# A change to a kernel

A Trainium2 kernel in raw Bass. Each change is traced through the code before it is run; then its result is given, and at the end why.

## The inputs

From the reference program:

~~~python
kernel_name = 'mk_macaron_d1_jaxref_r8_d968ab'
_drawn_inputs = setup_inputs
def setup_inputs(seed: int=0):
    np.random.seed(seed)
    _w = jnp.asarray
    def _L0_attn_setup():
        import jax, jax.numpy as jnp
        import numpy as np
        D_MODEL = 128
        N_HEADS = 4
        N_KV_HEADS = 2
        HEAD_DIM = D_MODEL // N_HEADS
        N_REP = N_HEADS // N_KV_HEADS
        EPS_RMS = 1e-06
        EPS_NORM = 1e-12
        def _rmsnorm(x, w):
            var = jnp.mean(jnp.square(x), axis=-1, keepdims=True)
            return x * jax.lax.rsqrt(var + EPS_RMS) * w
        def _l2norm(x):
            n = jnp.sqrt(jnp.sum(jnp.square(x), axis=-1, keepdims=True))
            return x / jnp.maximum(n, EPS_NORM)
        key = jax.random.key(seed)
        ks = jax.random.split(key, 8)
        B, L = (2, 512)
        s = 0.02
        return {'x': jax.random.normal(ks[0], (B, L, D_MODEL), dtype=jnp.float32), 'norm_w': jnp.ones((D_MODEL,), dtype=jnp.float32), 'Wq': jax.random.normal(ks[1], (D_MODEL, N_HEADS * HEAD_DIM), dtype=jnp.float32) * s, 'Wk': jax.random.normal(ks[2], (D_MODEL, N_KV_HEADS * HEAD_DIM), dtype=jnp.float32) * s, 'Wv': jax.random.normal(ks[3], (D_MODEL, N_KV_HEADS * HEAD_DIM), dtype=jnp.float32) * s, 'Wo': jax.random.normal(ks[4], (N_HEADS * HEAD_DIM, D_MODEL), dtype=jnp.float32) * s, 'gate': jnp.asarray(0.1, dtype=jnp.float32), 'log_temperature': jnp.asarray(np.log(10.0), dtype=jnp.float32)}
    _L0_attn_in = _L0_attn_setup()
    def _L0_ffn_setup():
        import jax, jax.numpy as jnp
        import numpy as np
        DIM = 128
        HIDDEN = 384
        SCALE = 1.0 / 127.0
        def _dequant(w_int, dtype):
            return w_int.astype(dtype) * jnp.asarray(SCALE, dtype)
        key = jax.random.key(seed)
        k_x, k_g, k_u, k_d = jax.random.split(key, 4)
        x = jax.random.normal(k_x, (4, 256, DIM), dtype=jnp.float32)
        w_gate = jax.random.randint(k_g, (HIDDEN, DIM), -127, 128, dtype=jnp.int32)
        w_up = jax.random.randint(k_u, (HIDDEN, DIM), -127, 128, dtype=jnp.int32)
        w_down = jax.random.randint(k_d, (DIM, HIDDEN), -127, 128, dtype=jnp.int32)
        return {'x': x, 'w_gate': w_gate, 'w_up': w_up, 'w_down': w_down}
    _L0_ffn_in = _L0_ffn_setup()
    _d = {'L0_attn_x': _L0_attn_in['x'], 'L0_attn_norm_w': _L0_attn_in['norm_w'], 'L0_attn_Wq': _L0_attn_in['Wq'], 'L0_attn_Wk': _L0_attn_in['Wk'], 'L0_attn_Wv': _L0_attn_in['Wv'], 'L0_attn_Wo': _L0_attn_in['Wo'], 'L0_attn_gate': _L0_attn_in['gate'], 'L0_attn_log_temperature': _L0_attn_in['log_temperature'], 'L0_ffn_w_gate': _L0_ffn_in['w_gate'], 'L0_ffn_w_up': _L0_ffn_in['w_up'], 'L0_ffn_w_down': _L0_ffn_in['w_down']}
    _x0 = _d['L0_attn_x']
    _d['L0_attn_x'] = jax.random.normal(jax.random.fold_in(jax.random.key(seed), 1), (8, 1024, 128), dtype=_x0.dtype)
    del _x0
    return _d
def setup_inputs(seed=0):
    import zlib
    import numpy as np
    out = dict(_drawn_inputs(seed))
    spreads = {'L0_attn_norm_w': (1.0, 0.6)}
    factors = {'L0_attn_Wq': 64.0, 'L0_attn_Wk': 64.0, 'L0_attn_Wv': 64.0, 'L0_attn_Wo': 64.0}
    for name, (base, spread) in spreads.items():
        noise = np.random.default_rng([zlib.crc32(name.encode()), seed]).standard_normal(out[name].shape)
        drawn = base * np.exp(spread * noise) if base else spread * noise
        out[name] = jnp.asarray(drawn.astype(out[name].dtype))
    for name, factor in factors.items():
        out[name] = (out[name] * factor).astype(out[name].dtype)
    return out
~~~

## The kernel

This version passes the check below. Parts that the changes do not touch are left out, as marked.

~~~python
import concourse.bass as bass
from concourse import mybir
from contextlib import ExitStack
dt = mybir.dt
ALU = mybir.AluOpType
ACT = mybir.ActivationFunctionType
AXX = mybir.AxisListType.X
def macaron_kernel(nc, x, norm_w, wq, wk, wv, wo, gate, log_temp, w_gate, w_up, w_down, out):
    f32, f16, bf16, i32 = dt.float32, dt.float16, dt.bfloat16, dt.int32
    P = 128
    B, L, D = x.shape
    HID = w_gate.shape[0]
# ... lines 13 to 20 left out
    NC = NT // TPC
    TPB = L // P
# ... lines 23 to 30 left out
    with ctx:
        def sb(name, shape, d=f32):
            return ctx.enter_context(nc.sbuf_tensor(name, shape, d))
        def sem(name):
            return ctx.enter_context(nc.semaphore(name))
# ... lines 36 to 51 left out
        NQKV = DQ + 2 * DK
# ... lines 53 to 88 left out
        AN = [sb(f"AN{i}", [P, TPC, P]) for i in range(2)]
        AS = [sb(f"AS{i}", [P, 2, TPC, P], f16) for i in range(2)]
# ... lines 91 to 105 left out
        V = [sb(f"V{i}", [P, TPB, NQKV]) for i in range(2)]
# ... lines 107 to 126 left out
        s_xin = [sem(f"s_xin{i}") for i in range(len(loads))]
        s_w = [sem(f"s_w{i}") for i in range(3)]
        s_lt, s_gate_in = sem("s_lt"), sem("s_gate_in")
        s_low, s_wtl = sem("s_low"), sem("s_wtl")
        (s_cast, s_wo_in, s_one, s_wready, s_wprep, s_wt, s_wpe, s_kact, s_const, s_hot) = [sem("s_" + n) for n in (
            "cast", "wo_in", "one", "wready", "wprep", "wt", "wpe", "kact", "const", "hot")]
        (s_stat, s_rstd, s_xn, s_xh, s_xl, s_gate, s_up, s_silu, s_h, s_hh, s_hl, s_dn,
         s_res, s_out, s_wd) = [sem("s_" + n) for n in (
            "stat", "rstd", "xn", "xh", "xl", "gate", "up", "silu", "h", "hh", "hl", "dn",
            "res", "out", "wd")]
        (a_stat, a_rstd, a_coef, a_xn, a_y, a_xh, a_xl, a_sq, a_ss, a_inv, a_qn, a_hi, a_h2, a_lo, a_full,
         a_free, a_cp, a_s, a_exp, a_pv, a_pvc, a_rd, a_on, a_oh, a_ol, a_mx, a_last) = [sem("a_" + n) for n in (
# ... lines 139 to 145 stand in the diff
            lo, hi = w_parts[r]
            return w_bank[r].bitcast(f16).rearrange("p (j n) -> p j n", n=P)[:, 0:hi - lo, :]
        block = ctx.enter_context(nc.Block())
        def drive(eng, step, n, head, tail):
            for i in range(head):
                step(i, i)
            with eng.Fori(0, (n - head - tail) // 2) as it:
                for u in range(2):
# ... lines 154 to 162 stand in the diff
                    if 0 <= k + off < NC and (op, k + off) not in early:
                        op(k + off, c + off)
            def single(i):
                step(i, i)
                if i in after:
                    after[i]()
            if not loop:
                for i in range(-hi, NC - lo):
                    single(i)
                return
            for i in range(-hi, first):
                single(i)
            with eng.Fori(0, (last - first) // 2) as it:
                for u in range(2):
                    step(first + u, it * 2 + (first + u))
            for i in range(last, NC - lo):
                single(i)
# ... lines 180 to 186 left out
        def o_norm(e, m, first=False):
            e.wait_ge(a_pvc, 2 * m + 2)
            if not first:
                e.wait_ge(a_ol, m)
            e.reciprocal(RD[:, :], PVS[:, 1, :]).then_inc(a_rd, 1)
            e.wait_ge(a_rd, m + 1)
            e.tensor_tensor(ON[:, :], PVS[:, 0, :], RD[:, :], ALU.mult).then_inc(a_on, 1)
        def last_pv_out(e):
            e.wait_ge(a_pv, B * NG)
            e.wait_ge(a_on, 2 * B - 1)
# ... lines 197 to 202 left out
        def last_split(e):
# ... lines 204 to 207 left out
            e.tensor_tensor(OL[:, :], ON[:, :], OH[:, :], ALU.subtract).then_inc(a_ol, 1)
# ... lines 209 to 219 left out
        def o_lo(e, m):
            e.wait_ge(a_oh, m + 1)
            e.tensor_tensor(OL[:, :], ON[:, :], OH[:, :], ALU.subtract).then_inc(a_ol, 1)
# ... lines 223 to 231 left out
        def ffn_dve(e, ph, only=None, after={}, between={}):
            def stats(k, c):
                if ph == 0:
                    loaded(e, c)
                g = c + NC * ph
                if g:
                    e.wait_ge(s_stat, 2 * g)
                for t in range(TPC):
                    i = e.bn_stats(bns[:, t, :], tile(c, t))
                i.then_inc(s_stat, 1)
            def aggregate(k, c):
# ... lines 243 to 248 left out
            def moments(k, c):
                stats(k, c)
                aggregate(k, c)
            def hidden(k, c):
# ... lines 253 to 255 left out
                if k >= 2 or ph:
                    e.wait_ge(s_dn, g - 1)
                e.scalar_tensor_tensor(H[k % 2][:, :, :], SG[:, :, :], k_isilu[:, 0:1], U,
                                       ALU.mult, ALU.mult).then_inc(s_h, 1)
            def residual(k, c):
# ... lines 261 to 267 left out
            def residual_of(c, dn, lo=0, hi=TPC):
                e.wait_ge(s_dn, c + NC * ph + 1)
                x_ = tiles(c)[:, lo:hi, :]
                e.scalar_tensor_tensor(x_, dn[:, lo:hi, :], k_ffn[:, 0:1], x_, ALU.mult, ALU.add).then_inc(s_res, 1)
            def amid(k, c):
# ... lines 273 to 285 left out
            def last_wo_out(k, c):
                if ph and k == 8:
                    e.wait_ge(a_last, 1)
                    e.scalar_tensor_tensor(tiles(2 * B - 1), XP.rearrange("p (t d) -> p t d", t=TPC),
                                           k_wo[:, 0:1], tiles(2 * B - 1), ALU.mult, ALU.add)\
                        .then_inc(a_last, 1)
            def x_lo(k, c):
                e.wait_ge(s_xl, c)
                e.wait_ge(s_xh, c + 1)
# ... lines 295 to 307 stand in the diff
            def rstd(k, c, n=2):
                g = c + NC * ph
# ... lines 310 to 328 left out
            def x_hi(k, c):
                g = c + NC * ph
                e.wait_ge(s_xn, g + 1)
                e.wait_ge(d_f[k % 2], (g - k % 2) * 8)
                e.tensor_copy(XS[k % 2][:, 0, :, :], XN[k % 2][:, :, :]).then_inc(s_xh, 1)
            def x_lo(k, c):
                e.wait_ge(s_xh, c + NC * ph + 1)
                if not ph and k == 2:
                    e.wait_ge(s_xl, 2)
                e.tensor_tensor(XS[k % 2][:, 1, :, :], XN[k % 2][:, :, :], XS[k % 2][:, 0, :, :],
                                ALU.subtract).then_inc(s_xl, 1)
            def h_lo(k, c):
# ... lines 341 to 343 left out
                e.tensor_tensor(HL[k % 2][:, :], hidden_16(k), HH[k % 2][:, :], ALU.subtract)\
                    .then_inc(s_hl, 1)
            def amid(k, c):
                if k in between:
                    between[k]()
            if only is not None:
                ops = dict(rstd=rstd, rstd_first=rstd_first, x_hi=x_hi, x_lo=x_lo)
                for name, c in only:
                    ops[name](c, c)
                return
            early = [(rstd_pair, 0), (x_lo, 0), (x_lo, 1)]
# ... lines 355 to 361 stand in the diff
                if k >= 2 or ph:
                    e.wait_ge(s_xl, g - 1)
                for t in range(TPC):
                    i = e.activation(XN[k % 2][:, t, :], tile(c, t), ACT.Identity,
                                     bias=NB[:, c, t:t + 1], scale=RS[:, c, t:t + 1])
                i.then_inc(s_xn, 1)
            def x_hi(k, c):
                g = c + NC * ph
                e.wait_ge(s_xn, g + 1)
                if k >= 2 or ph:
                    e.wait_ge(d_f[k % 2], (g - k % 2) * 8)
                if ph and k == 3:
                    e.wait_ge(s_xl, g)
                e.activation(XS[k % 2][:, 0, :, :], XN[k % 2][:, :, :], ACT.Copy).then_inc(s_xh, 1)
            def silu(k, c):
# ... lines 377 to 381 left out
            def h_hi(k, c):
# ... lines 383 to 386 left out
            def amid(k, c):
                if k in between:
                    between[k]()
            if only is not None:
                ops = dict(normalise=normalise, x_hi=x_hi, silu=silu)
                for name, c in only:
                    ops[name](c, c)
                return
# ... lines 395 to 403 stand in the diff
                for j in range(NJ):
                    bank_free(j)
                    for a, (wp, xp) in enumerate(passes):
# ... lines 407 to 409 left out
            def gate_(k, c):
# ... lines 411 to 418 left out
                if ph and k == 0:
                    e.wait_ge(a_exp, 2 * NG * B)
                products(k, 0, G).then_inc(s_gate, 1)
            def up(k, c):
# ... lines 423 to 427 left out
                def sums_copied(j):
                    if ph and k == 0 and j:
                        e.wait_ge(a_pvc, 4 * B - 2 + j)
                products(k, 1, U, sums_copied).then_inc(s_up, 1)
                if ph and k == NC - 1:
                    down_of(k - 2, c - 2)
# ... lines 434 to 441 stand in the diff
                if ph and k == NC - 2:
                    e.wait_ge(a_last, 2)
                elif ph and k == NC - 1:
                    e.wait_ge(s_res, g - 1)
                elif k >= 1 or ph:
                    e.wait_ge(s_res, g)
                dn = XP.rearrange("p (t d) -> p t d", t=TPC) if ph and k == NC - 2 else DN
                if ph == 0 and k == 0:
                    e.wait_ge(s_wtl, 1)
# ... lines 451 to 460 stand in the diff
                        e.wait_ge(s_hl, g + 1)
                    elif not wp:
                        e.wait_ge(s_hh, g + 1)
                    for t, j in split:
                        o = j * CH + t * P - CUT
# ... lines 466 to 472 stand in the diff
                        e.wait_ge(a_ol, 2 * B)
                    i = project(e, XP, (k - 4,))
# ... lines 475 to 486 stand in the diff
                    i_ = e.matmul(dst[:, t * P:(t + 1) * P], o_[:, t * P:(t + 1) * P],
# ... lines 488 to 490 left out
        NG = len(groups)
# ... lines 492 to 498 stand in the diff
            return [("m", half, h, t, kb) for h in range(NH) for t in range(TPC)
                    for kb in range(half + 1)]
        def bank_uses(shift):
            def planned(us):
                return [v for u in us
                        for v in ([u] if u[0] != "rows" else row_uses(u[1]) if shift else [])]
            def uses_in(k, g):
                us = MOVED.get(g, USES.get(g, [])) if k == 0 else USES.get(g, [])
                if k == B - 1 and g >= NG - 2:
                    us = USES[10] if g == NG - 1 else []
                return planned([u for u in us if not (u[0] != "wo" and k == B - 1)
# ... lines 510 to 523 left out
            def at_batch(s, k, b, v):
                return v if k is None or isinstance(b, int) else v + (b - k) * PER[s]
            def await_full(e, k, b, u):
                n = USE[k, u][0]
                e.wait_ge(a_full, at_batch(a_full, k, b, n + 1))
                return home(n)
# ... lines 530 to 532 left out
            return uses_in, await_full, await_read, seq, USE, home
# ... lines 534 to 540 stand in the diff
                n = width(g)
                G = b * NG + g
                if k * NG + g >= 1:
                    e.wait_ge(a_exp, 2 * G + hp - 1)
                if hp == 0 and i == 0:
                    e.wait_ge((d_u if shift else d_t)[qc], b * 16 + 16)
                diag = i >= TPC * qc
                for h in range(2):
                    o = SCORES[hp][:, h, 0:n]
                    i_ = e.matmul(o, QKT[k % 2][:, i // TPC, NH + hp, i % TPC * P:(i % TPC + 1) * P],
                                  QKT[k % 2][:, qc, 2 * hp + h, CH - n:CH], start=True, stop=True)
# ... lines 552 to 576 left out
            def use(k, b, u):
# ... lines 578 to 580 left out
                if n == 0:
                    e.wait_ge(a_fac, 13)
                if 1 <= n < 4:
                    e.wait_ge(a_cp, n)
# ... lines 585 to 590 left out
                if u[0] == "qkv":
                    half = u[1]
                    e.wait_ge(d_x[half], rb * 16 + 16)
# ... lines 594 to 614 left out
            if first is not None:
                use(None, None, ("qkv",) + first)
                return
            early = [u for k, u in seq if k is None and u[0] != "qkv" and u[:2] != ("m", 1)]
            late = [u for k, u in seq if k is None and u[0] != "qkv" and u not in early]
# ... lines 620 to 625 stand in the diff
            def keep_running(n):
                for _ in range(n):
# ... lines 628 to 638 stand in the diff
                        scores(k, b, g + 1, 0)
                        scores(k, b, g + 1, 1)
                    elif k + 1 < B:
                        scores(k + 1, b + 1, 0, 0)
                        scores(k + 1, b + 1, 0, 1)
                    else:
                        head()
                    weigh(k, b, g)
# ... lines 647 to 653 stand in the diff
            drive(e, step, B, 1, 3)
        def projections_read(e, shift):
            await_read = bank_uses(shift)[2]
            for i in (1, 0):
                await_read(e, B - 1, B - 1, ("wo", i))
        def att_act(e, shift, first=None):
            _, await_full, await_read, _, _, _ = bank_uses(shift)
            def exps(k, b, g):
                n = width(g)
                G = b * NG + g
                for hp in range(2):
                    e.wait_ge(a_s, 2 * G + hp + 1)
# ... lines 666 to 669 left out
            def x_hi(m, half):
                e.wait_ge(a_xn, m + 1)
                if m is not half:
                    e.wait_ge(d_x[half], (m - half) * 8)
                e.activation(AS[half][:, 0, :, :], AN[half][:, :, :], ACT.Copy).then_inc(a_xh, 1)
# ... lines 675 to 678 left out
            def v_out(kk, m, k, b, half, c):
                src = await_full(e, k, b, ("qkv", half, c))
                t0 = half * TPC + 2 * c
                e.activation(V[kk % 2][:, t0:t0 + 2, :], src.rearrange("p (t n) -> p t n", t=2),
                             ACT.Copy).then_inc(a_cp, 1)
            def squares(kk, m, k, b, half):
                await_read(e, k, b, ("qkv", half, 1))
# ... lines 686 to 690 left out
            def stack_hi(m, half):
                e.wait_ge(a_qn, m + 1)
                if not (isinstance(m, int) and m < 2):
                    e.wait_ge((d_u if shift else d_t)[half], (m - half) * 8)
# ... lines 695 to 713 left out
            def step(k, b):
                m0 = 2 * (b + 1)
                for g in range(NG):
# ... lines 717 to 722 left out
                    elif k + 1 < B:
# ... lines 724 to 728 left out
                    if k == B - 1 and g in HEAD:
                        ffn_act(e, 1, [("normalise", HEAD[g])])
# ... lines 731 to 743 stand in the diff
        def att_pool(e, first=None):
            def rstds(m, q):
                rstds_a(m, q)
                rstds_b(m, q)
            def rstds_a(m, q):
                e.wait_ge(a_stat, 2 * m + 2)
                if not (isinstance(m, int) and m < 4):
# ... lines 751 to 757 left out
            def rstds_b(m, q):
                e.wait_ge(a_coef, 5 * m - 7)
                e.tensor_tensor(RMS[q], RMS[q], nhalf[:, 0, :], ALU.pow).then_inc(a_rstd, 1)
                e.tensor_tensor(A1[q], rv[q], one[:, :], ALU.add).then_inc(a_coef, 1)
# ... lines 762 to 773 stand in the diff
                                ALU.subtract).then_inc(a_xl, 1)
            def stack_lo(m, half):
                e.wait_ge(a_hi, m + 1)
                qn = QN[half].rearrange("p t h d -> p h t d")
                e.tensor_tensor(ST[half][:, 0:NH, :, 2, :], qn[:, 0:NH, :, :],
                                ST[half][:, 0:NH, :, 0, :], ALU.subtract)
# ... lines 780 to 792 stand in the diff
                later = k + 2 < B
                q = 2 * (k % 2)
                if later:
                    rstds(m0 + 2, q)
                if k >= 1:
                    o_lo(e, b * 2 - 1)
                if not nxt:
                    ffn_pool(e, 1, [("rstd", 0), ("x_hi", 0), ("x_lo", 0), ("rstd", 2),
                                    ("x_hi", 1), ("x_lo", 1)])
# ... lines 802 to 813 left out
        def att_dve(e, shift, first=None):
            _, await_full, await_read, _, _, _ = bank_uses(shift)
            def stats(m, c, q):
                if isinstance(m, int) and m < 4:
                    e.wait_ge(s_res, m + 1)
                elif not (isinstance(m, int) and m < 6):
                    e.wait_ge(a_coef, 5 * m - 25)
                if not (isinstance(m, int) and m < 1):
                    e.wait_ge(a_stat, 2 * m)
                for t in range(TPC):
                    i = e.bn_stats(abns[:, t, :], tile(c, t))
                i.then_inc(a_stat, 1)
                e.wait_ge(a_stat, 2 * m + 1)
                e.memset(bridge[:, :], 0.0)
                for t in range(TPC):
                    i = e.bn_aggr(AMV[q][:, t, :], abns[:, t, :])
                i.then_inc(a_stat, 1)
            def normalise(m, c, q, part=(0, TPC)):
                if isinstance(m, int) and m < 2:
# ... lines 833 to 839 stand in the diff
                if part[1] == TPC:
                    i.then_inc(a_xn, 1)
            def add_norm(m, c, q):
                if isinstance(m, int) and m < 2:
                    e.wait_ge(a_fac, 13)
                else:
                    e.wait_ge(a_coef, 5 * m - 5)
                e.wait_ge(a_xn, m + 1)
                for t in range(TPC):
                    i = e.tensor_scalar(tile(c, t), tile(c, t), A1[q][:, t:t + 1], B1[q][:, t:t + 1],
                                        ALU.mult, ALU.subtract)
                i.then_inc(a_y, 1)
            def sums(m, half):
                e.wait_ge(a_sq, m + 1)
                e.tensor_reduce(SS[half][:, :, :], SQ[:, :, :].rearrange("p t (h d) -> p t h d", d=HD),
                                AXX, ALU.add).then_inc(a_ss, 1)
                e.wait_ge(a_ss, 2 * m + 1)
                e.tensor_scalar(SS[half][:, :, :], SS[half][:, :, :], 1.0 / (QSCALE * QSCALE), k_lim[:, 0:1],
                                ALU.mult, ALU.max).then_inc(a_ss, 1)
# ... lines 859 to 869 left out
            def norms(n, ss, lo, hi, rounds=(0, 3)):
                e.wait_ge(a_ss, ss)
                root(a_inv, n, SS2[:, lo:hi, :, :], R2[:, lo:hi, :, :], RT[:, lo:hi, :, :], rounds)
            def first_factors(part):
# ... lines 874 to 876 left out
                if part == 0:
                    e.wait_ge(a_stat, 4)
                    e.wait_ge(s_wtl, 3)
                    e.tensor_scalar(V1[:, 0, :, :], var, LN_EPS, None, ALU.add).then_inc(a_fac, 1)
                    e.wait_ge(a_fac, 1)
                    e.tensor_copy(FV[:, 0, :, :], V1[:, 0, :, :])
                    e.scalar_tensor_tensor(FV[:, 1, :, :], V1[:, 0, :, :], RMS_EPS, var, ALU.mult, ALU.add)\
                        .then_inc(a_fac, 1)
                    e.wait_ge(a_fac, 2)
# ... lines 886 to 890 left out
                e.wait_ge(a_fac, 12)
                e.tensor_copy(RF4[:, :, 0:2, :], Y)
                e.tensor_scalar(A4[:, 0:2, :], Y[:, 0, :, :], 1.0, None, ALU.add)
                e.tensor_tensor(B4[:, 0:2, :], Y[:, 0, :, :], mean, ALU.mult).then_inc(a_fac, 1)
            def unit(kk, done, m, half):
                e.wait_ge(a_inv, done)
                if not (isinstance(m, int) and m < 2):
                    e.wait_ge(a_lo, m - 1)
                t0 = half * TPC
                e.tensor_tensor(
                    QN[half][:, :, :, :],
# ... lines 902 to 907 stand in the diff
                    .then_inc(a_hi, 1)
            def stack_hi2(m, half):
                e.wait_ge(a_hi, m + 1)
                if shift and not (isinstance(m, int) and m < 2):
# ... lines 912 to 914 left out
            def rows(m, k, b, half):
                if not shift:
                    return
                for _, h, t, kb in [u[1:] for u in row_uses(half)]:
                    src = await_full(e, k, b, ("m", half, h, t, kb))
                    e.tensor_reduce(MX[:, kb, t, h:h + 1], src[:, 0:CH if kb < half else (t + 1) * P],
                                    AXX, ALU.max).then_inc(a_free, 1)
                await_read(e, k, b, ("m", half, NH - 1, TPC - 1, half))
                e.tensor_tensor(MN[:, :, :], MX[:, 0, :, :], MX[:, half, :, :], ALU.max)\
                    .then_inc(a_mx, 1)
                e.wait_ge(a_mx, 3 * m + 1)
                st = [ST[half][:, 0:NH, :, 3, i].rearrange("p h t -> p t h") for i in range(2)]
                e.tensor_scalar(st[0], MN[:, :, :], -1.0, None, ALU.mult).then_inc(a_mx, 1)
                e.wait_ge(a_mx, 3 * m + 2)
                e.scalar_tensor_tensor(st[1], MN[:, :, :], -1.0, st[0], ALU.mult, ALU.subtract)\
                    .then_inc(a_mx, 1)
            def wo_out(k, b, u, c):
                src = await_full(e, k, b, u).rearrange("p (t d) -> p t d", t=TPC)
                e.scalar_tensor_tensor(tiles(c), src, k_wo[:, 0:1], tiles(c), ALU.mult, ALU.add)\
# ... lines 934 to 971 stand in the diff
                later = k + 2 < B
                q = 2 * (k % 2)
                if later:
                    stats(m0 + 2, m0 + 2, q)
                if k >= 1:
                    o_norm(e, b * 2 - 1)
                if not nxt:
# ... lines 979 to 984 stand in the diff
                    norms(10 * b + 20, 4 * b + 8, 0, 2)
                if k >= 1:
                    wo_out(k, b, ("wo", 1), b * 2 - 1)
# ... lines 988 to 995 stand in the diff
                if k >= 1:
                    o_norm(e, b * 2)
                if later:
                    normalise(m0 + 2, m0 + 2, q)
                    normalise(m0 + 3, m0 + 3, q + 1)
                if nxt:
                    rows(m0, k, b, 0)
                if not nxt:
# ... lines 1004 to 1009 stand in the diff
                if nxt:
                    rows(m0 + 1, k, b, 1)
            drive(e, step, B, 1, 3)
            last_pv_out(e)
            wo_out(B - 1, B - 1, ("wo", 0), 2 * B - 2)
# ... lines 1015 to 1024 left out
        def turn_ffn(e, ph, c):
# ... lines 1026 to 1028 left out
                e.wait_ge(s_up, g - 1)
            e.dma_start(XT[c % 2].rearrange("p s (t n) -> p (s t) n", n=P),
# ... lines 1031 to 1037 stand in the diff
                        AS[m % 2].rearrange("p s t n -> p (s t) n"), transpose=True)\
                .then_inc(d_x[m % 2], 16)
        def turn(e, shift):
            def stack(m, heads, done):
# ... lines 1042 to 1061 left out
        def _(e):
# ... lines 1063 to 1069 left out
            for c in range(NC):
                if 2 + c < len(loads):
                    lo, hi = loads[2 + c]
# ... lines 1073 to 1080 stand in the diff
                e.dma_start(ot[:, c * TPC:(c + 1) * TPC, :], X[:, c * TPC:(c + 1) * TPC, :])\
                    .then_inc(s_out, 16)
# ... lines 1083 to 1094 left out
        def _(e):
# ... lines 1096 to 1114 left out
            ffn_pool(e, 0, [("rstd_first", 0), ("x_lo", 0), ("rstd_first", 1)])
            def down_weights():
                e.wait_ge(s_wtl, 3)
                e.tensor_tensor(WD[:, :, :], WT[:, 0, 2 * NJ:2 * NJ + NW, :],
                                WT[:, 1, 2 * NJ:2 * NJ + NW, :], ALU.add).then_inc(s_wd, 1)
# ... lines 1120 to 1129 stand in the diff
        def _(e):
            e.dma_start(normw[:, :], norm_w.rearrange("(p a) -> p a", a=1)).then_inc(s_wo_in, 16)
# ... lines 1132 to 1136 left out
            e.dma_start(gate_t[:, :], bass.AP(gate.tensor, 0, on_all)).then_inc(s_gate_in, 16)
# ... lines 1138 to 1145 left out
            def weights_out(r):
                e.wait_ge(s_wpe, 3 + r)
                lo, hi = w_parts[r]
                e.activation(w16[:, lo:hi, :], w_part(r), ACT.Copy).then_inc(s_wt, 1)
            weights_out(0)
            ffn_act(e, 0, [("normalise", 1), ("x_hi", 1)])
            weights_out(1)
            e.wait_ge(s_wready, 1)
            ffn_act(e, 0, [("silu", 0)])
            hot = is_hot(e)
# ... lines 1156 to 1164 stand in the diff
                ffn_act(e, 1, [("silu", 0)])
                ffn_act(e, 1, None, {0: lambda: ffn_act(e, 1, [("silu", 1)])})
# ... lines 1167 to 1170 left out
        def _(e):
# ... lines 1172 to 1177 left out
            def cast(lo, hi):
                return e.tensor_copy(w_flt[:, lo:hi, :], w_int[:, lo:hi, :]).then_inc(s_cast, 1)
# ... lines 1180 to 1228 left out
            def low_parts(*parts):
                for r in parts:
                    e.wait_ge(s_wpe, 3 + r)
                    lo, hi = w_parts[r]
                    e.tensor_copy(w16[:, lo:hi, :], w_part(r)).then_inc(s_wtl, 1)
            def low_parts_and_hidden():
# ... lines 1235 to 1253 left out
            def rows(*stage):
                return lambda: att_dve(e, False, stage)
            def stage(name):
                return lambda: att_dve(e, False, name)
# ... lines 1258 to 1273 stand in the diff
                ffn_dve(e, 1, [("hidden", 0)])
                last_reciprocal(e, 0)
                ffn_dve(e, 1, None, {}, {1: lambda: last_reciprocal(e, 1), 2: lambda: last_norm(e),
# ... lines 1277 to 1279 left out
        def _(e):
# ... lines 1281 to 1305 left out
            def first_projection(*part):
                def project_in():
                    e.wait_ge(s_wready, 3)
                    att_pe(e, False, part)
                return project_in
            def program(has_low):
                if has_low:
                    turn_weights((2, 3, 4))
                ffn_pe(e, 0, has_low, [("gate", 0)])
                if not has_low:
                    turn_weights((2,))
# ... lines 1317 to 1328 stand in the diff
                program(0)
            with e.Else():
# ... lines 1331 to 1351 left out
~~~

## The check

Each version is built for the chip and then run in the instruction-level simulator with its race detector on. The run must end, and the outputs must be finite and agree with the reference within bounds. A version can fail by a data race, a semaphore race, a deadlock, NaN or inf, wrong values, a read of memory that it has not written, or a refusal by the build. The simulator fills memory that was never written with NaN and refuses most reads of bytes that still belong to an earlier tile.

## Change 1, to the kernel above

~~~diff
--- before.py
+++ after.py
@@ -139,7 +139,7 @@
             "stat", "rstd", "coef", "xn", "y", "xh", "xl", "sq", "ss", "inv", "qn", "hi", "h2", "lo",
             "full", "free", "cp", "s", "exp", "pv", "pvc", "rd", "on", "oh", "ol", "mx", "last")]
         s_half, s_hl_last = sem("s_half"), sem("s_hl_last")
-        a_xh0, a_fac = sem("a_xh0"), sem("a_fac")
+        a_xh0, a_xh1, a_xl0, a_fac = [sem("a_" + n) for n in ("xh0", "xh1", "xl0", "fac")]
         d_f, d_x, d_t, d_u = [[sem(f"{n}{i}") for i in range(2)] for n in ("d_f", "d_x", "d_t", "d_u")]
         w16 = WT[:, :, :, :].rearrange("p s j n -> p (s j) n")
         def w_part(r):
@@ -154,9 +154,9 @@
                     step(head + u, it * 2 + (head + u))
             for i in range(n - tail, n):
                 step(i, i)
-        def pipeline(eng, ops, early=(), after={}, loop=False, end=0):
+        def pipeline(eng, ops, early=(), after={}, loop=False, end=0, begin=2):
             lo, hi = min(o for o, _ in ops), max(o for o, _ in ops)
-            first, last = 8 - lo, NC - hi - 2 - end
+            first, last = begin - lo, NC - hi - 2 - end
             first += (last - first) % 2
             def step(k, c):
                 for off, op in ops:
@@ -295,13 +295,13 @@
                 e.tensor_tensor(XS[k % 2][:, 1, :, :], XN[k % 2][:, :, :], XS[k % 2][:, 0, :, :],
                                 ALU.subtract).then_inc(s_xl, 1)
             if only is not None:
-                ops = dict(stats=stats, aggregate=aggregate, moments=moments, hidden=hidden, x_lo=x_lo, residual=residual)
+                ops = dict(stats=stats, aggregate=aggregate, moments=moments, hidden=hidden, x_lo=x_lo)
                 for name, c in only:
                     ops[name](c, c)
                 return
             early = [(op, c) for c in range(NE if ph else 4)
                      for op in (stats, aggregate)]
-            early += [(hidden, 0)] + [(residual, NC - 3)] * (1 - ph)
+            early += [(hidden, 0)]
             pipeline(e, [(0, hidden), (0, last_h_hi), (0, amid), (6, stats), (0, last_wo_out), (-1, residual), (6, aggregate), (0, last_h_lo)],
                      early, after)
         def ffn_pool(e, ph, only=None, after={}, between={}):
@@ -355,7 +355,7 @@
             if ph:
                 early = [(rstd_pair, c) for c in range(6)] + [(x_lo, c) for c in range(3)]
             pipeline(e, [(3, x_lo), (0, amid), (0, h_lo), (5, rstd_pair)], early, after)
-        def ffn_act(e, ph, only=None, between={}):
+        def ffn_act(e, ph, only=None, between={}, behind={}):
             def normalise(k, c):
                 g = c + NC * ph
                 e.wait_ge(s_rstd, 3 * group(g) + 3)
@@ -395,9 +395,7 @@
             early = [(normalise, 0), (normalise, 1), (x_hi, 0), (x_hi, 1), (silu, 0), (silu, 1)]
             if ph:
                 early += [(normalise, 2), (x_hi, 2)]
-            pipeline(e, [(0, silu), (3, normalise), (3, x_hi), (0, amid),
-                         (0, h_hi)],
-                     early)
+            pipeline(e, [(0, silu), (3, normalise), (3, x_hi), (0, amid), (0, h_hi)], early, behind)
         def ffn_pe(e, ph, low, only=None, after={}, banks_read=None):
             def products(k, w, out, bank_free=lambda j: None):
                 passes = [(0, 0), (0, 1)] + [(1, 0)] * low
@@ -434,8 +432,12 @@
             def down(k, c):
                 if not (ph and k == NC - 3):
                     down_of(k, c)
-            def down_of(k, c):
+            def down_tail(k, c):
+                down_of(k, c, (1,))
+            def down_of(k, c, halves=(0, 1)):
                 g = c + NC * ph
+                if not ph and k == NC - 1 and 0 in halves:
+                    halves = (0,)
                 e.wait_ge(s_h, g + 1)
                 if ph and k == 0:
                     banks_read()
@@ -451,10 +453,12 @@
                     e.wait_ge(s_wd, 1)
                 full = [(t, j) for j in range(NW) for t in range(TPC) if j * CH + t * P < CUT]
                 split = [(t, j) for j in range(NJ) for t in range(TPC) if j * CH + t * P >= CUT]
-                for n, (t, j) in enumerate(full):
+                for n, (t, j) in enumerate(full if 0 in halves else []):
                     e.matmul(dn[:, t, :], H[k % 2][:, j, t * P:(t + 1) * P], WD[:, j, :],
                              start=n == 0, stop=False, skip_group_check=True)
                 for hp, wp in [(0, 0), (0, 1)][:1 + low] + [(1, 0)]:
+                    if hp not in halves:
+                        continue
                     if hp and ph and k == NC - 1:
                         e.wait_ge(s_hl_last, 1)
                     elif hp:
@@ -466,7 +470,8 @@
                         i = e.matmul(dn[:, t, :], (HH, HL)[hp][k % 2][:, o:o + P],
                                      WT[:, wp, 2 * NJ + j, :], start=False, stop=hp == 1,
                                      skip_group_check=True)
-                i.then_inc(s_dn, 1)
+                if 1 in halves:
+                    i.then_inc(s_dn, 1)
             def last_wo(k, c):
                 if ph and 4 <= k < 8:
                     if k == 4:
@@ -475,12 +480,12 @@
                     if k == 7:
                         i.then_inc(a_last, 1)
             if only is not None:
-                ops = dict(gate=gate_, up=up)
+                ops = dict(gate=gate_, up=up, down_tail=down_tail)
                 for name, c in only:
                     ops[name](c, c)
                 return
             early = [(gate_, 0)] if ph else [(gate_, 0), (up, 0)]
-            pipeline(e, [(1, gate_), (-1, down), (0, last_wo), (1, up)], early, after, True, 0 if ph else 2)
+            pipeline(e, [(1, gate_), (-1, down), (0, last_wo), (1, up)], early, after, True, 0 if ph else 4, 8 if ph else 2)
         def project(e, dst, ts=range(TPC)):
             for t in ts:
                 for a, (o_, wp) in enumerate([(OH, 0), (OL, 0), (OH, 1)]):
@@ -492,7 +497,7 @@
         G0 = TPC
         USES = {0: [("qkv", 0, 0), ("qkv", 0, 1)], 1: [("qkv", 1, 0), ("qkv", 1, 1)],
                 3: [("wo", 1)], 8: [("rows", 0)], 10: [("wo", 0)], 11: [("rows", 1)]}
-        MOVED = {0: [], 1: [], 3: USES[0], 4: USES[1]}
+        MOVED = {0: [], 1: [], 4: USES[0], 6: USES[1], 8: [], 10: USES[8] + USES[10]}
         FIRST = [("qkv", h, c) for h in range(2) for c in range(2)] + [("rows", 0)]
         LATE = [("rows", 1)]
         def row_uses(half):
@@ -534,7 +539,7 @@
         def width(g):
             qc, i = groups[g]
             return CH - max(0, i - TPC * qc) * P
-        def att_pe(e, shift, first=None, head=None):
+        def att_pe(e, shift, first=None, head=None, down_tail=None):
             uses_in, _, await_read, seq, USE, home = bank_uses(shift)
             def scores(k, b, g, hp):
                 qc, i = groups[g]
@@ -620,6 +625,7 @@
             e.wait_ge(a_cp, 4)
             e.wait_ge(s_h, NC)
             if shift:
+                down_tail()
                 e.wait_ge(s_res, NC)
                 for u in early:
                     use(None, None, u)
@@ -628,11 +634,12 @@
                     e.matmul(XP, ident16[:, :], WT[:, 0, 0:4, :].rearrange("p j n -> p (j n)"), start=True,
                              stop=True)
             if not shift:
-                keep_running(8)
+                keep_running(3)
             scores(0, 0, 0, 0)
             scores(0, 0, 0, 1)
             if not shift:
-                keep_running(5)
+                down_tail()
+                keep_running(3)
             def step(k, b):
                 for g in range(NG):
                     if g + 1 < NG:
@@ -647,7 +654,7 @@
                     if k == 0 and g == 0:
                         for u in late:
                             use(None, None, u)
-                    if k == 0 and g == 3:
+                    if k == 0 and g == 4:
                         e.wait_ge(s_res, NC)
                     for u in uses_in(k, g):
                         use(k, b, u)
@@ -731,13 +738,16 @@
                     if k == 0 and g == G0 - 1:
                         pv_out(0, G0, True)
                     if k + 1 < B:
-                        g_ = g - 3 if k == 0 else g
+                        g_ = {4: 0, 6: 1}.get(g) if k == 0 else g
                         if g_ in (0, 1):
                             qkv_out(k + 1, m0 + g_, k, b, g_)
-                        g_ = g - 2 if k == 0 else g
+                        g_ = g - 4 if k == 0 else g
                         if g_ in (5, 6):
                             stack_hi(m0 + (g_ == 6), int(g_ == 6))
-                    if k + 2 < B and g in (9, 10):
+                    if k + 2 < B and k == 0 and g == 11:
+                        x_hi(m0 + 2, 0)
+                        x_hi(m0 + 3, 1)
+                    if k + 2 < B and k >= 1 and g in (9, 10):
                         x_hi(m0 + 2 + (g == 10), int(g == 10))
             drive(e, step, B, 1, 3)
             e.activation(warm[:, :], lt_t[:, :], ACT.Silu)
@@ -762,12 +772,11 @@
                 e.tensor_tensor(B1[q], rv[q], AMV[q][:, :, 0], ALU.mult).then_inc(a_coef, 1)
             def first_x_hi(m, half):
                 e.wait_ge(a_xn, m + 1)
-                if m >= 2:
-                    e.wait_ge(d_x[half], 16)
-                e.tensor_copy(AS[half][:, 0, :, :], AN[half][:, :, :]).then_inc(a_xh0, 1)
+                e.wait_ge(d_x[half], 16)
+                e.tensor_copy(AS[half][:, 0, :, :], AN[half][:, :, :]).then_inc(a_xh1, 1)
             def x_lo(m, half):
                 if isinstance(m, int) and m < 4:
-                    e.wait_ge(a_xh0, m + 1)
+                    e.wait_ge(a_xh1, m - 1)
                 else:
                     e.wait_ge(a_xh, m - 3)
                 e.tensor_tensor(AS[half][:, 1, :, :], AN[half][:, :, :], AS[half][:, 0, :, :],
@@ -780,13 +789,14 @@
                 e.tensor_tensor(ST[half][:, NH:NQK, :, 1, :], qn[:, NH:NQK, :, :],
                                 ST[half][:, NH:NQK, :, 0, :], ALU.subtract).then_inc(a_lo, 1)
             if first is not None:
-                {"rstds_a": rstds_a, "rstds_b": rstds_b, "x_hi": first_x_hi, "x_lo": x_lo,
-                 "stack_lo": stack_lo}[first[0]](first[1], first[1])
+                {"rstds_a": rstds_a, "rstds_b": rstds_b, "stack_lo": stack_lo}[first[0]](first[1], first[1])
                 return
             stack_lo(1, 1)
-            for m in range(2, 4):
-                first_x_hi(m, m - 2)
-                x_lo(m, m - 2)
+            first_x_hi(2, 0)
+            x_lo(2, 0)
+            rstds(3, 3)
+            first_x_hi(3, 1)
+            x_lo(3, 1)
             def step(k, b):
                 m0 = 2 * (b + 1)
                 nxt = k + 1 < B
@@ -833,7 +843,10 @@
                     e.wait_ge(a_fac, 13)
                 else:
                     e.wait_ge(a_rstd, m - 1)
-                    e.wait_ge(a_xl, m - 1)
+                    if isinstance(m, int) and m < 4:
+                        e.wait_ge(a_xl0, m - 1)
+                    else:
+                        e.wait_ge(a_xl, m - 3)
                 for t in range(*part):
                     i = e.tensor_scalar(AN[q % 2][:, t, :], tile(c, t), AMV[q][:, t, 0:1],
                                         RMS[q][:, t:t + 1], ALU.subtract, ALU.mult)
@@ -902,6 +915,16 @@
                     V[kk % 2][:, t0:t0 + TPC, 0:DQ + DK].rearrange("p t (h d) -> p t h d", d=HD),
                     R[half][:, :, :].unsqueeze(3).to_broadcast([P, TPC, NQK, HD]), ALU.mult)\
                     .then_inc(a_qn, 1)
+            def first_split(m):
+                e.wait_ge(a_xn, m + 1)
+                e.tensor_copy(AS[m][:, 0, :, :], AN[m][:, :, :]).then_inc(a_xh0, 1)
+                e.wait_ge(a_xh0, m + 1)
+                e.tensor_tensor(AS[m][:, 1, :, :], AN[m][:, :, :], AS[m][:, 0, :, :],
+                                ALU.subtract).then_inc(a_xl0, 1)
+            def first_v_out(c):
+                src = await_full(e, None, None, ("qkv", 0, c))
+                e.tensor_copy(V[0][:, 2 * c:2 * c + 2, :], src.rearrange("p (t n) -> p t n", t=2))\
+                    .then_inc(a_cp, 1)
             def first_stack_hi(m):
                 e.wait_ge(a_qn, m + 1)
                 e.tensor_copy(ST[m][:, :, :, 0, :].rearrange("p h t d -> p t h d"), QN[m][:, :, :, :])\
@@ -934,38 +957,41 @@
                     .then_inc(a_free, 1)
             if first == "sums":
                 sums(0, 0)
-                norms(0, 2, 0, 1, (0, 2))
                 return
             if first == "unit":
-                norms(0, 2, 0, 1, (2, 3))
+                norms(0, 2, 0, 1)
                 unit(0, 10, 0, 0)
-                first_stack_hi(0)
+                return
+            if first == "stack":
                 stack_hi2(0, 0)
+                sums(1, 1)
                 return
             if first == "second":
-                sums(1, 1)
                 norms(10, 4, 1, 2)
                 unit(0, 20, 1, 1)
                 first_stack_hi(1)
                 stack_hi2(1, 1)
                 normalise(2, 2, 2)
+                stats(3, 3, 3)
                 return
             if first == "third":
-                normalise(3, 3, 3)
                 for m in range(2):
                     add_norm(m, m, m)
+                normalise(3, 3, 3)
                 return
             if first is not None:
                 what, m, *part = first
                 if what == "factors":
                     first_factors(m)
+                elif what == "split":
+                    first_split(m)
+                elif what == "v_out":
+                    first_v_out(*part)
                 else:
                     {"stats": stats, "normalise": normalise}[what](m, m, m, *part)
                 return
             for half in range(2):
                 rows(half, None, None, half)
-            for m in range(2, 4):
-                add_norm(m, m, m)
             def step(k, b):
                 m0 = (b + 1) * 2
                 nxt = k + 1 < B
@@ -979,6 +1005,8 @@
                     ffn_dve(e, 1, [("moments", c) for c in range(4)])
                 if later:
                     stats(m0 + 3, m0 + 3, q + 1)
+                if k == 0:
+                    o_norm(e, b * 2, True)
                 if nxt:
                     sums(m0, 0)
                     sums(m0 + 1, 1)
@@ -988,8 +1016,6 @@
                 if nxt:
                     unit(k + 1, 10 * b + 30, m0, 0)
                     unit(k + 1, 10 * b + 30, m0 + 1, 1)
-                if k == 0:
-                    o_norm(e, b * 2, True)
                 if nxt:
                     stack_hi2(m0, 0)
                     stack_hi2(m0 + 1, 1)
@@ -1004,6 +1030,9 @@
                     ffn_dve(e, 1, [("moments", c) for c in range(4, NE)])
                 if nxt:
                     wo_out(k, b, ("wo", 0), b * 2)
+                if k == 0:
+                    for m in range(2, 4):
+                        add_norm(m, m, m)
                 if later:
                     add_norm(m0 + 2, m0 + 2, q)
                     add_norm(m0 + 3, m0 + 3, q + 1)
@@ -1031,7 +1060,10 @@
                         XS[c % 2].rearrange("p s t n -> p (s t) n"), transpose=True)\
                 .then_inc(d_f[c % 2], 16)
         def turn_x(e, m):
-            e.wait_ge(a_xl, m + 1)
+            if m < 2:
+                e.wait_ge(a_xl0, m + 1)
+            else:
+                e.wait_ge(a_xl, m - 1)
             if m >= 2:
                 e.wait_ge(a_cp, 2 * m - 2)
             e.dma_start(AXT[m % 2].rearrange("p s (t n) -> p (s t) n", n=P),
@@ -1073,8 +1105,8 @@
                     e.dma_start(X[:, lo * TPC:hi * TPC, :], xt[:, lo * TPC:hi * TPC, :])\
                         .then_inc(s_xin[2 + c], 16)
                 turn_ffn(e, 0, c)
-                if c in (13, 14):
-                    turn_x(e, c - 13)
+                if c in (12, 13):
+                    turn_x(e, c - 12)
             hot = is_hot(e)
             def store(c):
                 e.wait_ge(s_res, NC + c + 1)
@@ -1120,10 +1152,7 @@
             def first(*stages):
                 return lambda: [att_pool(e, stage) for stage in stages]
             ffn_pool(e, 0, None, {-1: down_weights,
-                                  9: first(("x_hi", 0), ("x_lo", 0)), 10: first(("x_hi", 1), ("x_lo", 1)),
-                                  11: first(("rstds_a", 2)),
-                                  15: first(("rstds_b", 3))},
-                     {13: first(("rstds_b", 2), ("rstds_a", 3)), 14: first(("stack_lo", 0))})
+                                  12: first(("rstds_a", 2)), 13: first(("stack_lo", 0)), 14: first(("rstds_b", 2))})
             att_pool(e)
             ffn_pool(e, 1)
         @block.scalar
@@ -1156,9 +1185,9 @@
             def first(*stages):
                 return lambda: [att_act(e, False, stage) for stage in stages]
             ffn_act(e, 0, None, {0: lambda: ffn_act(e, 0, [("silu", 1)]),
-                                 13: first(("v_out", 0, 0), ("v_out", 0, 1), ("squares", 0)),
-                                 14: first(("v_out", 1, 0)),
-                                 15: first(("v_out", 1, 1), ("squares", 1))})
+                                 13: first(("v_out", 1, 0)),
+                                 14: first(("stack_hi", 0), ("v_out", 1, 1), ("squares", 1))},
+                    {12: first(("squares", 0))})
             e.activation(warm[:, :], lt_t[:, :], ACT.Exp)
             e.wait_ge(s_wready, 2)
             def finish():
@@ -1258,16 +1287,20 @@
             def weights_and_rows():
                 rows("normalise", 1)()
                 weights_low()
+            def split_and_copy():
+                rows("split", 1)()
+                rows("v_out", 0, 0)()
+            def copy_and_stats():
+                rows("v_out", 0, 1)()
+                rows("stats", 2)()
             def factors_and_weights():
                 rows("factors", 1)()
                 weights_factors()
-            ffn_dve(e, 0, None, {-3: lambda: low_parts(2), -2: low_parts_and_hidden, NC - 1: stage("second")},
+            ffn_dve(e, 0, None, {-3: lambda: low_parts(2), -2: low_parts_and_hidden, 12: stage("sums"), NC - 1: stage("second")},
                     {1: weights_scaled, 2: rows("stats", 0), 3: rows("stats", 1), 4: rows("factors", 0),
                      5: factors_and_weights, 6: rows("factors", 2), 7: rows("factors", 3),
-                     8: rows("normalise", 0, (0, 2)), 9: rows("normalise", 0, (2, 4)),
-                     10: weights_and_rows, 11: rows("stats", 2), 12: rows("stats", 3),
-                     13: stage("sums"), 14: stage("unit"),
-                     15: lambda: ffn_dve(e, 0, [("residual", NC - 3)])})
+                     8: rows("normalise", 0), 9: rows("split", 0), 10: weights_and_rows,
+                     11: split_and_copy, 12: copy_and_stats, 13: stage("unit"), 14: stage("stack")})
             stage("third")()
             hot = is_hot(e)
             def finish():
@@ -1317,12 +1350,14 @@
                 ffn_pe(e, 0, has_low, [("up", 0)])
                 if not has_low:
                     turn_weights((3, 4))
-                ffn_pe(e, 0, has_low, None, {11: first_projection(0, 0), 12: first_projection(0, 1),
-                                             13: first_projection(1, 0), 14: first_projection(1, 1)})
+                ffn_pe(e, 0, has_low, None, {10: first_projection(0, 0), 11: first_projection(0, 1),
+                                             12: first_projection(1, 0), 13: first_projection(1, 1)})
                 def head():
                     ffn_pe(e, 1, has_low, [("gate", 0)])
+                def down_tail():
+                    ffn_pe(e, 0, has_low, [("down_tail", NC - 1)])
                 def attention(e_, shift):
-                    att_pe(e_, shift, None, head)
+                    att_pe(e_, shift, None, head, down_tail)
                     ffn_pe(e_, 1, has_low, None, {}, lambda: projections_read(e_, shift))
                 by_heat(e, attention, hot)
             with e.If(low < 1):
~~~

### Trace

1. Hunks in order.
- Semaphores `a_xh1`, `a_xl0` are added.
- `pipeline` gets `begin=2`; `first = begin - lo`.
- `ffn_dve` loses the early `residual(NC-3)`; `ffn_act` gains `behind`.
- `down_of` gets `halves`; a `down_tail` finishes chunk 15 in bank DN. The phase 0 PE loop uses `end=4, begin=2`.
- `MOVED` is rewritten, `keep_running` counts change, and `s_res >= NC` moves from g=3 to g=4.
- ACT's k=0 actions move to g=4, 6, 9, 10, 11.
- Pool's first splits and `rstds(3,3)` move; counts on `a_xl` shift by two for m>=2.
- DVE gets `first_split` (AS, AN) and `first_v_out` (V[0], `a_cp`). The stages are redistributed, `o_norm(0)` comes earlier, and `add_norm(2,3)` comes later.
- SP runs `turn_x` after chunks 12 and 13. The callback tables of Pool, ACT, DVE and PE change.

2. PE loop. NC = 8·1024/512 = 16. The lowest and highest offsets are -1 and 1. In phase 0, first = 2+1 = 3 and last = 16-1-2-4 = 9, difference 6. Singles cover -1..2, the loop has 3 trips with k=3,4 and c=3..8, and singles cover 9..16. Parity is kept: c = 2·it+3 matches k=3. Callbacks 10..13 are all in singles. Phase 1 passes 8 and 0, so first = 9 and last = 13, as before. Waits such as `e.wait_ge(s_res, g)` use the symbolic c. The conditions of `gate_` and `up` are partly left out; they cannot be checked for small k.

3. Split down. `down(15)` runs with halves (0,): waits `s_h`, writes `full` with start at n==0, then the hp=0 passes, and no `s_dn`. `down_tail` is called with (1,): `0 in halves` is false, `full` is skipped, `s_hl >= 16` is met by Pool's `h_lo(15)`, matmuls use start=False, then `s_dn` becomes 16. `i` is bound by the hp=1 pass. Its wait `s_res >= 15` needs `residual(14)`, which DVE does at step 15 after `down(14)`. Does anything clear DN's bits in between? With shift, `down_tail()` precedes every use. Without shift, `keep_running` writes XP and `scores` writes SCORES; later uses that need the residual follow `s_res >= NC` at g=4. Placement of SCORES is left out, but the passing code issued those scores before its `s_res >= NC` wait while `residual(15)` could still read DN, so the banks are apart.

4. Cycle through `down_tail`? DVE's `residual(15)` at step 16 waits for `s_dn` 16, and so PE must pass `scores(0,0,0,·)`, which wait for `d_t[0] >= 16`. That needs stack 0 only: `unit` on DVE at 13, `stack_hi(0)` on ACT at 14, `stack_hi2(0,0)` on DVE at 14, `stack_lo(0)` on Pool after 13. None lies behind step 16. It closes if SP turns stack 0 before `turn_x(3)`, since `normalise(3)` is in "third" behind `residual(15)`. SP's order in `turn` is left out.

5. First projections. `turn_x(0)` follows `turn_ffn(0,12)`, which needs `s_up` 11, reached at PE step 9. `a_xl0 >= 1` comes from `rows("split", 0)` at DVE 9. PE's callback 10 then runs. DVE at 11 splits m=1, then `first_v_out(0)` gives `a_cp` 1; PE's callback 11 waits `a_cp` 1. DVE at 12 needs `up(12)` from PE step 11, copies, and gives `a_cp` 2. PE's callback 12 needs `a_cp` 2 and `d_x[1]` 16; `turn_x(1)` needs `s_up` 12 (PE step 10) and `a_xl0` 2 (DVE 11). ACT at 13 copies (1,0) to give 3; PE's callback 13 follows; ACT at 14 gives 4. No circle.

6. `a_cp` now has two incrementing engines. Can the ACT increment come before DVE's second? ACT waits for `a_full` of the third use, which PE issues after `if 1 <= n < 4: e.wait_ge(a_cp, n)` with n=2. The order is fixed. `a_hi` likewise: ACT's increment for m=0 is awaited by `stack_hi2(0,0)` before DVE's `first_stack_hi(1)`.

7. Squares and sums. ACT's `behind` at 12 squares half 0 after `a_cp` 2; DVE's `sums(0,0)` after 12 waits `a_sq` 1. ACT's step 12 holds `x_hi(15)`, waiting `d_f[1] >= 112`, i.e. seven turns 1..13, already reachable. DVE at 14 does `sums(1,1)` with `a_sq` 2 from ACT at 14, which needs PE's callback 13. `norms(0,2,0,1)` now does all three rounds, then `unit` waits `a_inv` 10. Same total.

8. AN and AS. `first_split` waits `a_xn >= m+1` and `a_xh0 >= m+1`, so the Vector RAW has a semaphore. `normalise(2)` waits `a_xl0 >= 1`, `normalise(3)` 2. `normalise(4)` waits `a_xl >= 1`, which is `x_lo(2)`. `first_x_hi` waits `d_x[half] >= 16`, so the AS turn has finished; `turn_x(2)` waits `a_xl >= 1` and `a_cp >= 2`, freeing AXT[0]. `if m < 2` on a loop expression? `AXT[m % 2]` indexes a Python list, so m is an integer.

9. Statistics. DVE at 12: `stats(2)` gives `a_stat` 6; Pool after 12 takes `rstds_a(2)`, after 14 `rstds_b(2)`. `stats(3)` in "second" gives 8, then Pool's `rstds(3,3)` gives `a_rstd` 2, needed by `normalise(3)` in "third". Before it Pool needs `a_hi` 2, `a_xn` 3 and `d_x[0]` 16, all available.

10. `add_norm(2,3)` after `wo_out` of k=0: the order of `a_y` stays 0,1,2,3,4,5. They use A1[2], A1[3]; step 0 uses q=0,1, and k=1's Pool refill of q=2 awaits `a_stat` 14, issued later by DVE. Tiles 2 and 3 get their `wo_out` only at k=1. Closed.

11. Batch 0 schedule. `o_norm(0)` needs `a_pvc` 2, from ACT at g=3, ahead of `qkv_out` at g=4 and 6. `stack_hi` falls at g=9 and 10. PE's uses at g=10 are rows 0 then wo 0, matching DVE's `rows(m0)` then `wo_out`. DVE reaches `rows` after `stack_hi2(m0+1)`, whose ACT part at g=10 needs at most scores 11, issued before the uses. `x_hi(4)`, `x_hi(5)` at g=11 need `a_xn` 5 and 6, reached before `rows`.

12. `MOVED` no longer holds key 3, so k=0, g=3 falls back to `USES[3]`, the `("wo", 1)`. DVE consumes that only for k>=1. The filter in `uses_in` continues on a line left out; whether it drops wo 1 at k=0 is not shown. The printed filter is visibly unfinished, so no fault can be claimed. ACT's dispatch for "stack_hi" is also in left out lines.

13. Weighing: no printed line yields a race or cycle. The riskiest new access is the late accumulation into DN by `down_tail`, closed by start=False and by the `s_res >= NC` wait before other uses. Residual risk sits in hidden lines: the g=3 filter, SP's turn order and the ACT dispatch. The forecast is that the version passes.

Verdict before the run: it passes the check (chance of passing: 77 in 100).

### Result

The version passed the check.

## Why change 1 passed

A near version deadlocked:

~~~text
DeadlockException: Deadlock detected!
simulate(): machine quiescent with 36 timeline(s) still parked — deadlock:
  core 0 I-142: parked on SemWait { wait: SyncWait { sync_type: semaphore, id: 154, ant_name: Some("a_lo"), wait_mode: sem_ge_imm, wait_value: Some(4), wait_reg: None }, receive_overhead_ns: 0 }
  core 0 I-1452: parked on SemWait { wait: SyncWait { sync_type: semaphore, id: 144, ant_name: Some("a_xn"), wait_mode: sem_ge_imm, wait_value: Some(5), wait_reg: None }, receive_overhead_ns: 4 }
  core 0 I-4093: parked on SemWait { wait: SyncWait { sync_type: semaphore, id: 152, ant_name: Some("a_hi"), wait_mode: sem_ge_imm, wait_value: Some(4), wait_reg: None }, receive_overhead_ns: 7 }
[cut]
~~~

From that version to this one:

~~~diff
--- before.py
+++ after.py
@@ -498,5 +498,5 @@
         USES = {0: [("qkv", 0, 0), ("qkv", 0, 1)], 1: [("qkv", 1, 0), ("qkv", 1, 1)],
                 3: [("wo", 1)], 8: [("rows", 0)], 10: [("wo", 0)], 11: [("rows", 1)]}
-        MOVED = {0: [], 1: [], 4: USES[0], 6: USES[1]}
+        MOVED = {0: [], 1: [], 4: USES[0], 6: USES[1], 8: [], 10: USES[8] + USES[10]}
         FIRST = [("qkv", h, c) for h in range(2) for c in range(2)] + [("rows", 0)]
         LATE = [("rows", 1)]
@@ -745,5 +745,8 @@
                         if g_ in (5, 6):
                             stack_hi(m0 + (g_ == 6), int(g_ == 6))
-                    if k + 2 < B and g in (9, 10):
+                    if k + 2 < B and k == 0 and g == 11:
+                        x_hi(m0 + 2, 0)
+                        x_hi(m0 + 3, 1)
+                    if k + 2 < B and k >= 1 and g in (9, 10):
                         x_hi(m0 + 2 + (g == 10), int(g == 10))
             drive(e, step, B, 1, 3)
~~~

The schedule of batch 0 is the tight place. With k = 0, `m0` is 2. DVE runs `stack_hi2(m0 + 1, 1)`, which waits `a_hi` 4, before `normalise(m0 + 2, m0 + 2, q)`, which brings `a_xn` to 5. The fourth `a_hi` is ACT's `stack_hi(3)`, which `g_ = g - 4` puts at g = 10.

The near version let ACT run `x_hi(4, 0)` at g = 9, waiting `a_xn` 5. ACT therefore waited for DVE, and DVE waited for an ACT instruction one group later. The message shows both halves: I-1452 on `a_xn` 5 and I-4093 on `a_hi` 4. I-142 on `a_lo` 4 is a further wait downstream. Here both `x_hi` calls for k = 0 sit at g = 11, behind both `stack_hi` calls.

The move of `USES[8]` to g = 10 likely closes a second circle. With shift, row matmuls at g = 8 would wait for DVE's bank reads in `rows`, behind `stack_hi2(3)`, while ACT needs scores 10, issued by PE only at g = 9. At g = 10 scores 11 are already issued. The message does not name that pair and the bank plan is partly left out; it was not run separately.

The deciding rule comes from the code: each engine follows its written order, so a wait must not precede the work that its producer needs.

On a chip. No chip run of this version is shown, and a pass in the simulator leaves that open.

The trace in hindsight. The forecast was right. Step 11 decided it: `stack_hi` at g = 9 and 10, and `x_hi` at g = 11. It did not spell out the circle through `a_hi` 4 and `a_xn` 5, but its order closes it.

Step 10 is false in "Tiles 2 and 3 get their `wo_out` only at k=1": chunk 2 gets it at k = 1 through `b * 2`, chunk 3 at k = 2 through `b * 2 - 1`. Both still follow `add_norm`.

Steps 2, 3, 4, 8 and 12 leaned on left-out lines: conditions of `gate_` and `up`, bank placement, SP's `turn` order, the callers of `turn_x`, the `uses_in` filter and ACT's dispatch. The pass settles these doubts for the simulator only.

To carry over. When work is moved between groups of an interleaved ACT, DVE and PE schedule, check that each moved wait stands behind every instruction on its own engine that the awaited producer needs first, as `x_hi` must stand behind `stack_hi(3)` here.
